# A change to a kernel

A Trainium2 kernel in raw Bass. Each change is traced through the code before it is run; then its result is given, and at the end why.

## The inputs

From the reference program:

~~~python
kernel_name = 'mk_gps_d1_gnn_r32_6f88d7'
~~~

The reference program's inputs, by name, type and shape:

~~~text
x: float32 [625, 256]
src: int32 [20625]
dst: int32 [20625]
edge_attr_64: float32 [20625, 64]
L0_gnn_Wn: float32 [3, 256, 256]
L0_gnn_bn: float32 [3, 256]
L0_gnn_We: float32 [3, 64, 256]
L0_gnn_be: float32 [3, 256]
L0_gnn_Wc: float32 [3, 512, 256]
L0_gnn_bc: float32 [3, 256]
L0_gnn_gamma: float32 [3, 256]
L0_gnn_beta: float32 [3, 256]
L0_mix_t: float32 [4]
L0_mix_w_qkv: float32 [256, 384]
L0_mix_mem_kv: float32 [2, 4, 32, 4]
L0_mix_w_out: float32 [128, 256]
L0_mix_b_out: float32 [256]
L0_mix_g_out: float32 [256]
L0_mix_g_pre: float32 [256]
L0_ffn_w1s: float32 [255, 256]
L0_ffn_b1s: float32 [255]
L0_ffn_w2s: float32 [255, 256, 256]
L0_ffn_b2s: float32 [255, 256]
~~~

## The kernel

This version passes the check below. Parts that the changes do not touch are left out, as marked.

~~~python
import numpy as np
import concourse.bass as bass
from concourse import mybir
from contextlib import ExitStack
F32 = mybir.dt.float32
BF16 = mybir.dt.bfloat16
F16 = mybir.dt.float16
I32 = mybir.dt.int32
ALU = mybir.AluOpType
ACT = mybir.ActivationFunctionType
AX = mybir.AxisListType
N = 625
D = 256
TP = 128
NT = 5
R = NT * TP
LAST = N - 4 * TP
DE = 64
EC = DE + 2
EP = 125
EB = 2 * EP
NB = 83
EG = 6
NG = -(-NB // EG)
HR = 7
ED = 3
IDLE = 256
WX = 11
JX = WX * NT
BD = 92
E_AT = 7 * 512
E_CUT = 512 - WX + 1
E_TAIL = 6 * 512 + (N - 6 * BD) * NT
NL = 3
H, DH, MEM = 4, 32, 4
HID = H * DH
LEVELS = 8
NODES = 2 ** LEVELS - 1
LEAVES = 2 ** (LEVELS - 1)
WIN = 64
NW = 10
RING = 64
PAIRS = RING // 2
EARLY = 25
NS = 16
HEAD = 8
NLHS = 5
SUM_BANKS = (0, 1, 2, 3, 5, 6)
NSEC = 4
RU = 12
EPS_LN = 1e-5
EPS_NORM = 1e-12
SORTED = range(1, LEVELS)
ORDER = (6, 3, 1, 4, 7, 2, 5)
PLACE = {l: t for t, l in enumerate(ORDER)}
FIXED = {l: [n for n in range(2 ** l) if n < HEAD or n % 2] for l in SORTED}
MOVED = {l: 2 ** l - len(FIXED[l]) for l in SORTED}
UNITS = {l: MOVED[l] + NW - 1 for l in SORTED}
BASE = {l: sum(UNITS[m] for m in ORDER[:PLACE[l]]) for l in SORTED}
BASE2 = {l: sum(len(FIXED[m]) for m in ORDER[:PLACE[l]]) for l in SORTED}
PAIR0 = {l: sum(2 ** (m - 1) for m in ORDER[:PLACE[l]]) for l in SORTED}
U = sum(UNITS.values())
U2 = sum(len(f) for f in FIXED.values())
COLS = {l: slice(BASE[l], BASE[l] + UNITS[l]) for l in SORTED}
RR = 7
PMT_AT = ((7, 66), (2, 7), (2, 8), (5, 8), (5, 12))
HALF = ((0, 512), (512, R))
LG_AT = ((5, 0), (5, NODES), (6, 0), (6, NODES), (7, 0))
B2_AT = tuple([(1, k) for k in range(2, 9)] + [(2, k) for k in range(4, 7)])
UPPER = [(l, k) for l in ORDER for k in range(UNITS[l]) if k < len(FIXED[l]) or (l, k) in B2_AT]
UP = {lk: n for n, lk in enumerate(UPPER)}
UP_FIXED = [UP[l, k] for l in ORDER for k in range(len(FIXED[l]))]
Z2_AT = ((4, 0), (7, 0), (5, 0), (4, D), (7, D))
TOP_V = (NW - 1) * WIN * 1025
TOP_PE = (RING - 1) * 4096 + (NW - 1) * D
TOP_E = 4095 * 4097
class Chain:
    def __init__(self, eng, sem):
        self.eng, self.sem, self.n = eng, sem, 0
    def __call__(self, ins):
        ins.then_inc(self.sem, 1)
        self.n += 1
    def wait(self):
        self.eng.wait_ge(self.sem, self.n)
def rows(i):
    return TP if i < NT - 1 else LAST
def graph_layer(nc, x, src, dst, edge, Wn, bn, We, be, Wc, bc, gamma, beta, w_qkv, mem_kv, w_out, b_out, g_out,
                g_pre, w1s, b1s, w2s, b2s, out):
    ctx = ExitStack()
    with ctx:
        def sem(name):
            return ctx.enter_context(nc.semaphore(name))
        def sb(name, shape, dt=F32):
            return ctx.enter_context(nc.sbuf_tensor(name, shape, dt))
        def part(region, at, p, *dims):
            n = int(np.prod(dims))
            names = "abcd"[:len(dims)]
            flat = region[0:p, at:at + n]
            if len(dims) == 1:
                return flat
            return flat.rearrange(f"p ({' '.join(names)}) -> p {' '.join(names)}", **dict(zip(names, dims)))
        def part16(region, at, p, dt, *dims):
            n = int(np.prod(dims))
            names = "abcd"[:len(dims)]
            flat = region[0:p, at:at + n // 2].bitcast(dt)
            if len(dims) == 1:
                return flat
            return flat.rearrange(f"p ({' '.join(names)}) -> p {' '.join(names)}", **dict(zip(names, dims)))
        xin = sb("xin", [128, NT, D])
        acc = sb("acc", [128, NT, D])
        vecT = sb("vecT", [128, 2, 13])
        vec_b = sb("vec_b", [128, 4 * D])
# ... lines 113 to 117 left out
        ident = sb("ident", [128, 128])
        ones = sb("ones", [128, 128])
# ... lines 120 to 122 left out
        iota = sb("iota", [128, R], F16)
        row0 = sb("row0", [128, 1])
# ... lines 125 to 147 left out
        row65 = sb("row65", [128, 1])
        cols = sb("cols", [128, NT, LEVELS])
        colp = sb("colp", [128, NT, LEVELS, 3], BF16)
        colr = sb("colr", [128, NT, LEVELS])
        count = sb("count", [128, 1])
        rank = sb("rank", [128, NT])
        rowid = sb("rowid", [128, NT])
        Fw = sb("Fw", [NW - 1, LEVELS])
        Mw = sb("Mw", [NW - 1, LEVELS])
        Ow = sb("Ow", [NW - 1, LEVELS])
        Hw = sb("Hw", [NW - 1, LEVELS])
        nid = sb("nid", [128, U])
        tab_pe = sb("tab_pe", [1, U], I32)
        tab_v = sb("tab_v", [1, U], I32)
        reg = sb("reg", [128, 25768 + 11800])
        reg_r = reg[:, 0:25768]
        reg_q = reg[:, 25768:]
# ... lines 165 to 204 left out
        AT = part(reg_q, 0, 128, NT, R)
# ... lines 206 to 210 left out
        ET = part(reg_q, 7680, 66, R)
# ... lines 212 to 222 left out
        Pm = part16(reg_q, 8920, 128, BF16, NT, R)
# ... lines 224 to 228 left out
        xin_flat = xin[:, :, :].rearrange("p t d -> p (t d)")
# ... lines 230 to 239 left out
        xs = [part(reg_q, 7000 + b * 2 * R, 128, 2, R) for b in range(2)]
        lhs = part(reg_w, 4672, 128, NLHS, 2, WIN)
        lhs2 = part(reg_q, 9560, 128, NLHS, 2, WIN)
        consts = part(reg_q, 10200, 128, D)
        acc2 = part(reg_w, 2880, 128, NW * D // 2)
        second = part(reg_w, 4160, 128, NSEC, D // 2)
        rank_row = vec_b[:, 0:R]
        rdiag = part(xin_flat, 640, 128, NT, TP)
        PmT = part(reg, 0, 128, NT, R)
        os_ = part(reg_q, 7680, 128, NT, D)
        fin = part(reg_q, 8960, 128, NT, D)
        ps = ctx.enter_context(nc.psum_tensor("ps", [128, 8, 512], F32))
        ps_flat = ps[:, :, :].rearrange("p b c -> p (b c)")
        lg_pairs = ps[:, 5:7, 0:2 * NODES].rearrange("p b (t n) -> p b t n", t=2)
        in_idx, in_x, in_vec, in_we, in_bc, in_wq, in_mkv, in_wo, in_w1s, in_late = (
            sem(n) for n in ("in_idx", "in_x", "in_vec", "in_we", "in_bc", "in_wq", "in_mkv", "in_wo", "in_w1s",
                             "in_late"))
        in_w = [sem(f"in_w{l}") for l in range(NL)]
        in_ed = [sem(f"in_ed{b}") for b in range(ED)]
        in_ring = [sem(f"in_ring{b}") for b in range(NS)]
        s_out = sem("stored")
        v_chain, s_chain, g_chain = sem("v_chain"), sem("s_chain"), sem("g_chain")
        x_pad, made = sem("x_pad"), sem("made")
        MADE = {n: i + 1 for i, n in enumerate((
            "ident", "lhs", "e65", "ones", "thr", "iota", "below", "row0", "kk", "ones_b", "zeros_b", "bd",
            "er_ones", "rowid", "row65"))}
        idx_ready, p_idx, idx_T, tabs_e = sem("idx_ready"), sem("p_idx"), sem("idx_T"), sem("tabs_e")
        p_vec, lhs_cols, p_we, s_we = sem("p_vec"), sem("lhs_cols"), sem("p_we"), sem("s_we")
        p_wnT, s_wnT, p_raug, s_raug, p_w12, s_w12 = (sem(n) for n in (
            "p_wnT", "s_wnT", "p_raug", "s_raug", "p_w12", "s_w12"))
        var_r, s_rstd, xn_ready, p_xnT, s_hT, wq_ready = (sem(n) for n in (
            "var_r", "s_rstd", "xn_ready", "p_xnT", "s_hT", "wq_ready"))
        ss_ready, s_nrm, s16_ready, p_qkv, s_qkv = (sem(n) for n in ("ss_ready", "s_nrm", "s16_ready", "p_qkv", "s_qkv"))
        p_att, v_mkv, v_km, v_sub, s_exp = (sem(n) for n in ("p_att", "v_mkv", "v_km", "v_sub", "s_exp"))
        P_ATT = {n: i + 1 for i, n in enumerate(("mkv", "kT", "kmax", "context", "sums", "qT", "values"))}
# ... lines 275 to 281 left out
        AT_V = {b: n + 1 for n, b in enumerate((0, "heads", 2, 4, 6))}
        AT_S = {b: n + 1 for n, b in enumerate((1, 3, 5))}
# ... lines 284 to 291 left out
        colp_ready, tabs_u, pool_tabs, below_ready = (sem(n) for n in ("colp_ready", "tabs_u", "pool_tabs", "below_ready"))
        TABS = {n: i + 1 for i, n in enumerate(("steps", "nodes", "addresses"))}
        p_sort, s_sort, p_rows, s_rows, p_spread, spread_read, xs_ready = (sem(n) for n in (
            "p_sort", "s_sort", "p_rows", "s_rows", "p_spread", "spread_read", "xs_ready"))
        lhs_full, used, lhs2_full, used2, cleared, added = (sem(n) for n in (
            "lhs_full", "used", "lhs2_full", "used2", "cleared", "added"))
        rdiag_ready, p_rr, s_rr, g_PmT, os_ready, p_fin, fin_ready = (sem(n) for n in (
            "rdiag_ready", "p_rr", "s_rr", "g_PmT", "os_ready", "p_fin", "fin_ready"))
        def loads_of(p):
            return (in_ring[p % NS], 16 * (p // NS + 1))
        def level_of(p):
            return [l for l in ORDER if PAIR0[l] <= p][-1]
        def last_step(p):
            l = level_of(p)
            if MOVED[l] == 0:
                return BASE[l] + UNITS[l]
            return BASE[l] + max(p - PAIR0[l] + 6, HEAD + 1)
        def blocks(g):
            return range(g * EG, min((g + 1) * EG, NB))
        def registers(ap, engine, top):
            _, values = nc.values_load_multi_w_load_instructions(
                ap, engines=[engine], min_val=0, max_val=top,
                skip_runtime_bounds_check_because="tables of columns that are clamped where they are made")
            return values
        def within(value, top):
            return nc.s_assert_within(value, 0, top,
                                      skip_runtime_bounds_check_because="fields of packed tables, clamped where they are made")
        block = ctx.enter_context(nc.Block())
        def edge_group(e, g):
            to, sem_ = raw[:, g % ED, :].rearrange("p (b c) -> p b c", b=EG), in_ed[g % ED]
            n = len(blocks(g)) - (g == NG - 1)
            frm = edge[g * EG * EB:(g * EG + n) * EB, :].rearrange("(b p c) f -> p b (c f)", p=EP, c=2)
            e.dma_start(to[0:112, 0:n, :], frm[0:112]).then_inc(sem_, 16)
            e.dma_start(to[112:EP, 0:n, :], frm[112:EP]).then_inc(sem_, 16)
            if g == NG - 1:
                last = edge[(NB - 1) * EB:(NB - 1) * EB + EP, :]
                e.dma_start(to[0:63, n, 0:DE], last[0:EP:2]).then_inc(sem_, 16)
                e.dma_start(to[63:EP, n, 0:DE], last[1:EP:2]).then_inc(sem_, 16)
        def raw_loaded(g):
            return (in_ed[g % ED], 32 * (g // ED + 1) + (32 if g == NG - 1 else 0))
        def at_bank(b):
            d0, d1 = (b * BD + (WX - 1 if b else 0)), min((b + 1) * BD, N)
            o = (d0 - b * BD) * NT
            return (AT[:, :, d0:d1].rearrange("p t d -> p d t"),
                    ps[:, b, o:o + (d1 - d0) * NT].rearrange("p (d t) -> p d t", t=NT))
        @block.sync
        def _(e):
            for j, v in ((1, dst), (0, src)):
                cut = (NB - 1) * EB
                e.dma_start(idxi[0:NB - 1, j, :], v[0:cut].rearrange("(g e) -> g e", e=EB)).then_inc(in_idx, 16)
                for h in range(2):
                    e.dma_start(idxi[NB - 1:NB, j, h * EP:(h + 1) * EP], v[cut:cut + EP].unsqueeze(0)).then_inc(in_idx, 16)
            e.dma_start(we, We.rearrange("l p d -> p l d")).then_inc(in_we, 16)
            for l in range(NL):
                e.dma_start(wn[:, :, l, :], Wn[l].rearrange("(k p) d -> p k d", p=128)).then_inc(in_w[l], 16)
                e.dma_start(wc[:, :, l, :], Wc[l].rearrange("(k p) d -> p k d", p=128)).then_inc(in_w[l], 16)
                edge_group(e, l)
            e.dma_start(wo, w_out).then_inc(in_wo, 16)
            e.dma_start(bout_b[:, :], b_out.partition_broadcast(128)).then_inc(in_wo, 16)
            e.dma_start(gout_b[:, :], g_out.partition_broadcast(128)).then_inc(in_wo, 16)
            e.dma_start(w1[:, 0, :], w1s[0:128, :]).then_inc(in_w1s, 16)
            e.dma_start(w1[0:127, 1, :], w1s[128:NODES, :]).then_inc(in_w1s, 16)
            for g in range(NL, NG):
                if g >= ED:
                    e.wait_ge(er_ready, g - ED + 1)
                edge_group(e, g)
            e.dma_start(gamma_b[:, :], gamma[NL - 1].partition_broadcast(128)).then_inc(in_late, 16)
            e.dma_start(beta_b[:, :], beta[NL - 1].partition_broadcast(128)).then_inc(in_late, 16)
            e.dma_start(b1_b[:, :], b1s.partition_broadcast(128)).then_inc(in_late, 16)
            e.dma_start(b2t[:, 0, :], b2s[0:128, :]).then_inc(in_late, 16)
            e.dma_start(b2t[0:127, 1, :], b2s[128:NODES, :]).then_inc(in_late, 16)
            e.dma_start(w_root[:, :, :], w2s[0].rearrange("(k p) d -> p k d", p=128)).then_inc(in_late, 16)
            def pair(p):
                l = level_of(p)
                n0 = 2 ** l - 1 + 2 * (p - PAIR0[l])
                e.dma_start(ring[:, p % PAIRS, :].rearrange("p (n c) -> p n c", n=2),
                            w2s[n0:n0 + 2].rearrange("n (p k) d -> p n (k d)", p=128)
                            ).then_inc(in_ring[p % NS], 16)
            e.wait_ge(edges_end, 1)
            e.wait_ge(s_w1T, 1)
            for p in range((NODES - 1) // 2):
                if p == 23:
                    e.wait_ge(l_y, NT)
                if p == EARLY:
                    e.wait_ge(v_rank, 1)
                    e.wait_ge(x_rest, 4)
                    e.wait_ge(g_gw, 1)
                    e.wait_ge(s_root, NT)
                if p == EARLY + 5:
                    e.wait_ge(colp_ready, 1)
                    e.wait_ge(s_gwT, NT)
                if p >= NS:
                    e.wait_ge(*loads_of(p - NS))
                if p >= PAIRS:
                    e.wait_ge(used, last_step(p - PAIRS))
                pair(p)
            out_v = out[0:4 * TP, :].rearrange("(t p) d -> p t d", p=TP)
            for i in range(NT - 1):
                e.wait_ge(fin_ready, i + 1)
                e.dma_start(out_v[:, i, :], fin[:, i, :]).then_inc(s_out, 16)
            e.wait_ge(fin_ready, NT)
            e.dma_start(out[4 * TP:4 * TP + 112, :], fin[0:112, NT - 1, :]).then_inc(s_out, 16)
            e.dma_start(out[4 * TP + 112:N, :], fin[112:LAST, NT - 1, :]).then_inc(s_out, 16)
            e.wait_ge(s_out, 16 * (NT + 1))
        @block.gpsimd
        def _(e):
            c = Chain(e, g_chain)
            e.memset(xin[96:128, NT - 1, :], 0.0).then_inc(x_pad, 1)
            e.wait_ge(x_pad, 1)
            c(e.memset(ident[:, :], 0.0))
            c.wait()
            e.affine_select(out=ident[:, :], in_=ident[:, :], compare_op=ALU.not_equal, fill=1.0, base=0,
                            pattern=[[-1, 128]], channel_multiplier=1).then_inc(made, 1)
            c(e.memset(lhs_e, 0.0))
            e.memset(lhs_n, 0.0).then_inc(made, 1)
            c(e.memset(e65, 0.0))
            c.wait()
            e.memset(e65[:, 65:66], 1.0).then_inc(made, 1)
            e.memset(ones[:, :], 1.0).then_inc(made, 1)
            c(e.iota(thr[:, 0:6], [[BD, 6]], base=BD, channel_multiplier=0, allow_small_or_imprecise_dtypes=True))
            e.memset(thr[:, 6:7], float(E_CUT)).then_inc(made, 1)
            e.iota(iota[:, :], [[1, R]], base=0, channel_multiplier=0,
                   allow_small_or_imprecise_dtypes=True).then_inc(made, 1)
            c(e.memset(below[:, :], 1.0))
            c.wait()
            e.affine_select(out=below[:, :], in_=below[:, :], compare_op=ALU.is_gt, fill=0.0, base=0,
                            pattern=[[1, 128]], channel_multiplier=-1).then_inc(made, 1)
            e.iota(row0[:, :], [[0, 1]], base=0, channel_multiplier=1,
                   allow_small_or_imprecise_dtypes=True).then_inc(made, 1)
# ... lines 421 to 434 left out
            for h in range(H):
# ... lines 436 to 438 left out
                    c.wait()
                else:
                    ins.then_inc(made, 1)
            e.wait_ge(made, MADE["bd"])
            c(e.memset(er[:, 2 * NB - 1, 0:DE], 0.0))
            e.memset(er[:, :, DE:EC], 1.0).then_inc(made, 1)
            for w in range(NT):
                ins = e.tensor_scalar(rowid[:, w:w + 1], row0[:, :], float(w * TP), None, ALU.add)
                if w < NT - 1:
                    c(ins)
                else:
                    ins.then_inc(made, 1)
            e.tensor_scalar(row65[:, :], row0[:, :], DE + 0.5, None, ALU.is_gt).then_inc(made, 1)
            e.wait_ge(xn_ready, NT)
            e.wait_ge(wq_ready, 2)
            e.tensor_tensor(xin[:, :, :], xin[:, :, :], acc[:, :, :], ALU.add).then_inc(g_xx, 1)
            e.wait_ge(acc_ready, 1)
            c(e.memset(sel, 1.0))
# ... lines 457 to 460 left out
            e.affine_select(out=sel, in_=sel, compare_op=ALU.is_ge, fill=0.0, base=2,
                            pattern=[[3, LEVELS], [0, 128]], channel_multiplier=-1).then_inc(pool_tabs, 1)
            c(e.memset(tab_v[:, :], 0))
            c(e.memset(below_f, 1.0))
            c.wait()
            e.affine_select(out=below_f, in_=below_f, compare_op=ALU.is_gt, fill=0.0, base=0,
                            pattern=[[1, 128]], channel_multiplier=-1).then_inc(below_ready, 1)
            for l in SORTED:
                ins = e.memset(first[:, COLS[l]], float(2 * PAIR0[l]))
# ... lines 470 to 498 left out
            for i in range(NT):
                e.wait_ge(s_root, i + 1)
                e.tensor_tensor(acc[:, i, :], acc[:, i, :], root[:, i, :], ALU.add).then_inc(g_acc, 1)
            c(e.memset(acc2, 0.0))
            e.wait_ge(tabs_u, TABS["addresses"])
            c.wait()
            for n, (l, k) in enumerate(UPPER):
# ... lines 506 to 509 left out
                if n >= 1:
                    e.wait_ge(added, n)
                if k < len(FIXED[l]):
                    to = acc2[:, bass.ds(within(offs[k % RU] >> 10, (NW - 1) * WIN) * (D // 2 // WIN), D // 2)]
                    e.tensor_tensor(to, to, second[:, (BASE2[l] + k) % NSEC, :], ALU.add).then_inc(added, 1)
                else:
                    i, half = divmod(B2_AT.index((l, k)), 2)
                    to = acc[half * WIN:(half + 1) * WIN, i, :]
                    e.tensor_tensor(to, to, consts[half * WIN:(half + 1) * WIN, :], ALU.add).then_inc(added, 1)
        @block.scalar
        def _(e):
            c = Chain(e, s_chain)
            e.dma_start(xin[:, 0:NT - 1, :], x[0:4 * TP, :].rearrange("(t p) d -> p t d", p=TP)).then_inc(in_x, 16)
            e.wait_ge(x_pad, 1)
            e.dma_start(xin[0:112, NT - 1, :], x[4 * TP:4 * TP + 112, :]).then_inc(in_x, 16)
            e.dma_start(xin[112:LAST, NT - 1, :], x[4 * TP + 112:N, :]).then_inc(in_x, 16)
            e.dma_start(vrow[12:13, :], g_pre.unsqueeze(0)).then_inc(in_vec, 16)
            for r, v in enumerate((bn, be, gamma, beta)):
                e.dma_start(vrow[3 * r:3 * r + 3, :], v).then_inc(in_vec, 16)
            e.dma_start(wq, w_qkv.rearrange("(k p) d -> p k d", p=128)).then_inc(in_wq, 16)
            e.dma_start(mkv[:, :, :], mem_kv.rearrange("s h d m -> (h d) s m")).then_inc(in_mkv, 16)
            e.dma_start(bcr, bc.unsqueeze(0)).then_inc(in_bc, 16)
            def features(g):
                if g == 0:
                    e.wait_ge(made, MADE["er_ones"])
                e.wait_ge(*raw_loaded(g))
                n = 2 * len(blocks(g)) - (g == NG - 1)
                e.copy(er[:, 2 * g * EG:2 * g * EG + n, 0:DE],
                       raw[:, g % ED, 0:n * DE].rearrange("p (n f) -> p n f", f=DE)).then_inc(er_ready, 1)
            def wn_T(l):
                e.wait_ge(p_wnT, l + 1)
                e.copy(WnT[:, l % 2, :, :], ps[:, 5, :].rearrange("p (f k) -> p f k", f=2)).then_inc(s_wnT, 1)
            def raug(l):
                e.wait_ge(p_raug, l + 1)
                e.copy(rhs_aug[:, l, :], ps[0:66, 6, 0:D]).then_inc(s_raug, 1)
            def w12(l):
                for k in range(2):
                    e.wait_ge(p_w12, 2 * l + k + 1)
                    e.copy(W12[:, k, l, :], ps[:, 4 + 3 * k, :]).then_inc(s_w12, 1)
            def z2_first(i):
                e.wait_ge(l_z2, i + 1)
                e.copy(z2_0[:, i, :], ps[:, Z2_AT[i][0], Z2_AT[i][1]:Z2_AT[i][1] + D]).then_inc(l_z2e, 1)
# ... lines 552 to 616 left out
            def at_part(b):
                at_to, at_frm = at_bank(b)
                e.copy(at_to, at_frm).then_inc(at_ready_s, 1)
            def c_part(n):
                c0, c1 = HALF[n]
                e.wait_ge(p_c, n + 1)
                e.copy(c_row[:, c0:c1], ps[:, 7, 0:c1 - c0]).then_inc(c_ready, 1)
# ... lines 624 to 634 left out
                def relu(i):
                    e.wait_ge(l_t, l * NT + i + 1)
                    for k in range(2):
                        ins = e.activation(hT[:, k, i * TP:(i + 1) * TP], ps[:, 5 + i % 3, k * TP:(k + 1) * TP], ACT.Relu,
                                           bias=vecT[:, k, 9 + l:10 + l], scale=vecT[:, k, 6 + l:7 + l])
                        if k == 0:
                            c(ins)
                        else:
                            ins.then_inc(l_hT, 1)
# ... lines 644 to 651 left out
            def cut(q, n, frm):
                i0, i1 = (0, NT - 1, NT)[n:n + 2]
                e.copy(xp[:, q, i0:i1, :], frm[:, i0:i1, :]).then_inc(x_cut, 1)
            e.wait_ge(l_r, NL * NT + 1)
            e.activation(rstd[:, 0:NT - 1], rv[:, 1, 0:NT - 1], ACT.Sqrt).then_inc(l_sq, 1)
            def x_T(i):
                e.wait_ge(p_xnT, NT + i + 1)
                e.copy(hT[:, :, i * TP:(i + 1) * TP],
                       ps[:, i, 0:2 * TP].rearrange("p (k t) -> p k t", k=2)).then_inc(s_hT, 1)
# ... lines 661 to 686 left out
            def sorted_tokens(m):
                k, (c0, c1) = m // 2, HALF[m % 2]
                e.wait_ge(p_sort, m + 1)
                e.copy(xsT[:, k, c0:c1], ps[:, m, 0:c1 - c0]).then_inc(s_sort, 1)
            sorted_tokens(0)
            sorted_tokens(1)
            e.wait_ge(p_rows, 1)
            c(e.copy(leaf_rows[:, 0:512], ps[0:3 * LEVELS, 5, :]))
            e.copy(leaf_rows[:, 512:R], ps[0:3 * LEVELS, 6, 0:R - 512]).then_inc(s_rows, 1)
            for n, (c0, c1) in enumerate(HALF):
                e.wait_ge(p_spread, n + 1)
                e.copy(nleaf[:, c0:c1], ps[:, (4, 7)[n], 0:c1 - c0]).then_inc(spread_read, 1)
            sorted_tokens(2)
            sorted_tokens(3)
            e.wait_ge(g_acc, NT)
            for i in range(NT):
                e.wait_ge(p_gwT, i + 1)
                c(e.copy(gwT[:, 0, i * TP:(i + 1) * TP], ps[:, (7, 2)[i % 2], 0:TP]))
                e.copy(gwT[0:127, 1, i * TP:(i + 1) * TP], ps[0:127, (7, 2)[i % 2], TP:2 * TP]).then_inc(s_gwT, 1)
            for n, (l, k) in enumerate(UPPER):
                e.wait_ge(used2, n + 1)
                bank = SUM_BANKS[n % len(SUM_BANKS)]
                if k < len(FIXED[l]):
                    b = BASE2[l] + k
                    if b >= NSEC:
                        e.wait_ge(added, UP_FIXED[b - NSEC] + 1)
                    c(e.copy(second[0:64, b % NSEC, :], ps[64:128, bank, 0:D // 2]))
                    e.copy(second[64:128, b % NSEC, :], ps[64:128, bank, D // 2:D]).then_inc(cleared, 1)
                else:
                    j = B2_AT.index((l, k))
                    if j >= 2:
                        e.wait_ge(added, UP[B2_AT[j - 2]] + 1)
                    e.copy(consts[j % 2 * WIN:(j % 2 + 1) * WIN, :], ps[64:128, bank, 0:D]).then_inc(cleared, 1)
                if (l, k) == (RR, 12):
                    e.wait_ge(p_rr, 1)
                    e.copy(rank_row[:, 0:4 * TP], ps[:, 7, :]).then_inc(s_rr, 1)
                if (l, k) == (RR, 17):
                    e.wait_ge(p_rr, 2)
                    e.copy(rank_row[:, 4 * TP:], ps[:, 7, 0:TP]).then_inc(s_rr, 1)
        @block.vector
        def _(e):
            c = Chain(e, v_chain)
            e.wait_ge(in_x, 48)
            for i in range(NT):
                c(e.bn_stats(stats[:, i, :], xin[:, i, :]))
# ... lines 732 to 910 left out
            def at_part(b):
                at_to, at_frm = at_bank(b)
                e.tensor_copy(at_to, at_frm).then_inc(at_ready, 1)
# ... lines 914 to 925 left out
            def times_share(l, i):
                if l > 0:
                    e.wait_ge(l_hT, (l - 1) * NT + i + 1)
                tile = slice(i * TP, (i + 1) * TP)
                e.tensor_tensor(hTc[:, :, tile], hT[:, :, tile], c_row[:, tile].unsqueeze(1).broadcast_to([128, 2, TP]),
                                ALU.mult).then_inc(hc_ready, 1)
# ... lines 932 to 962 left out
            def tile_end(i):
                e.wait_ge(g_y, i + 1)
                e.scalar_tensor_tensor(out=acc[:, i, :], in0=y[:, i, :], scalar=0.0, in1=acc[:, i, :], op0=ALU.max,
                                       op1=ALU.add).then_inc(x1_ready, 1)
                e.wait_ge(x1_ready, i + 1)
                c(e.bn_stats(stats[:, i, :], acc[:, i, :]))
            def norm_end(i0, i1):
                c.wait()
                for i in range(i0, i1):
                    c(e.bn_aggr(mv[:, i, :], stats[:, i, :]))
                c.wait()
                c(e.tensor_scalar(rv[:, 0, i0:i1], mv[:, i0:i1, 1], EPS_LN, None, ALU.add))
                c.wait()
                e.reciprocal(rv[:, 1, i0:i1], rv[:, 0, i0:i1]).then_inc(l_r, 1)
                e.wait_ge(l_sq, NL * NT + (1 if i0 == 0 else 2))
                for i in range(i0, i1):
                    e.tensor_scalar(xf[:, i, :], acc[:, i, :], mv[:, i, 0:1], rstd[:, i:i + 1], ALU.subtract,
                                    ALU.mult).then_inc(xn_ready, 1)
# ... lines 981 to 1080 left out
            def level_rows(t, n):
                c0, c1 = HALF[n]
                if n == 0:
                    if t > 1:
                        e.wait_ge(lhs_full, BASE[ORDER[t - 1]])
                        e.wait_ge(lhs2_full, BASE2[ORDER[t - 1]])
                    c(e.tensor_scalar(nrow[:, t % 2 * R:(t % 2 + 1) * R], nleaf, LEVELS - 1 - ORDER[t], None,
                                      ALU.logical_shift_right))
                e.wait_ge(p_spread, 2 * t + n + 3)
                e.tensor_tensor(xs[t % 2][:, :, c0:c1], xsT[:, :, c0:c1],
                                ps[:, 5 + n if t == 0 else 7, 0:c1 - c0].unsqueeze(1).broadcast_to([128, 2, c1 - c0]),
                                ALU.mult).then_inc(spread_read, 1)
            def masked(to, t, off, node):
                nodes = nrow[:, t % 2 * R:(t % 2 + 1) * R]
                return e.scalar_tensor_tensor(out=to, in0=nodes[:, bass.ds(off, WIN)].unsqueeze(1).broadcast_to([128, 2, WIN]),
                                              scalar=node, in1=xs[t % 2][:, :, bass.ds(off, WIN)], op0=ALU.is_equal,
                                              op1=ALU.mult)
            e.wait_ge(s_sort, 4)
            level_rows(0, 0)
            level_rows(0, 1)
            for t, l in enumerate(ORDER):
                e.wait_ge(spread_read, 2 * t + 4)
                c.wait()
                for k in range(UNITS[l]):
                    u = BASE[l] + k
                    if u % RU == 0:
                        offs = registers(tab_v[0:1, u:min(u + RU, U)], mybir.EngineType.DVE, TOP_V)
                    if u >= NLHS:
                        e.wait_ge(used, u - NLHS + 1)
                    masked(lhs[:, u % NLHS, :, :], t, within(offs[u % RU] & 1023, (NW - 1) * WIN), nid[:, u:u + 1]
                           ).then_inc(lhs_full, 1)
# ... lines 1112 to 1115 left out
                        masked(lhs2[:, b % NLHS, :, :], t, within(offs[u % RU] >> 10, (NW - 1) * WIN), float(FIXED[l][k])
                               ).then_inc(lhs2_full, 1)
                    if k == 3 and t < len(ORDER) - 1:
                        level_rows(t + 1, 0)
                    if k == 6 and t < len(ORDER) - 1:
                        level_rows(t + 1, 1)
                    if k == 8 and l == RR:
                        e.tensor_tensor(rdiag, ident[:, :].unsqueeze(1).broadcast_to([128, NT, TP]),
                                        rank[:, :].unsqueeze(2).broadcast_to([128, NT, TP]), ALU.mult
                                        ).then_inc(rdiag_ready, 1)
                    if (l, k) in PMT_AT:
                        w = PMT_AT.index((l, k))
                        e.wait_ge(s_rr, 2)
                        e.wait_ge(made, MADE["rowid"])
                        e.wait_ge(used, last_step(PAIRS * 3 + 3))
                        e.tensor_scalar(PmT[:, w, :], rank_row, rowid[:, w:w + 1], None, ALU.is_equal).then_inc(g_PmT, 1)
            e.wait_ge(used, U)
            e.wait_ge(added, len(UPPER))
            moved = ps_flat[0:WIN, 0:2 * NT * D].rearrange("p (j h d) -> p j h d", j=NT, h=2)
            fixed = acc2.rearrange("p (j h d) -> p j h d", j=NT, h=2)
            for j in (slice(0, 1), slice(1, NT)):
                for h in range(2):
                    for q in range(2):
                        cols_q = slice(q * D // 2, (q + 1) * D // 2)
                        e.tensor_tensor(os_[h * WIN:(h + 1) * WIN, j, cols_q], moved[:, j, h, cols_q],
                                        fixed[q * WIN:(q + 1) * WIN, j, h, :], ALU.add).then_inc(os_ready, 1)
            for i in range(NT):
                e.wait_ge(p_fin, i + 1)
                e.tensor_tensor(fin[:, i, :], ps[:, (5, 6, 7, 0, 1)[i], 0:D], acc[:, i, :], ALU.add).then_inc(fin_ready, 1)
        @block.tensor
        def _(e):
            def mm(to, lhsT, rhs, start, stop):
                return e.matmul(to, lhsT, rhs, start=start, stop=stop, skip_group_check=True)
            def tr(to, frm, k):
                return e.transpose(to, frm, ident[0:k, 0:k])
            def keep_busy(bank, n):
                for _ in range(n):
                    mm(ps[:, bank, :], zeros_b[:, 0:128], zeros_b[:, :], False, False)
            e.wait_ge(made, MADE["ident"])
            e.wait_ge(in_we, 16)
            for l in range(NL):
# ... lines 1157 to 1163 left out
            def wn_T(l):
                e.wait_ge(in_w[l], 32)
                if l > 0:
                    e.wait_ge(s_wnT, l)
                for f in range(2):
                    for k in range(2):
                        ins = tr(ps[:, 5, f * 256 + k * 128:f * 256 + (k + 1) * 128], wn[:, k, l, f * 128:(f + 1) * 128], 128)
                ins.then_inc(p_wnT, 1)
# ... lines 1172 to 1184 left out
            def w12(l):
                e.wait_ge(s_wnT, l + 1)
                for k in range(2):
                    if l == 0:
                        e.wait_ge(s_we, 1)
                    else:
                        e.wait_ge(s_w12, 2 * l + k - 1)
                    for half in range(2):
                        for f in range(2):
                            ins = mm(ps[:, 4 + 3 * k, half * D:(half + 1) * D], WnT[:, l % 2, f, k * 128:(k + 1) * 128],
                                     wc[:, 2 * half + f, l, :], f == 0, f == 1)
                    ins.then_inc(p_w12, 1)
# ... lines 1197 to 1265 left out
            def z2_first(i):
                b, o = Z2_AT[i]
                if i >= 3:
                    e.wait_ge(l_z2e, i - 2)
                for k in range(2):
                    ins = mm(ps[:, b, o:o + D], hT[:, k, i * TP:(i + 1) * TP], W12[:, k, 0, D:2 * D], k == 0, k == 1)
                ins.then_inc(l_z2, 1)
# ... lines 1273 to 1319 left out
            def h_w2(l, tiles):
                for i in tiles:
                    e.wait_ge(l_hT, (l - 1) * NT + i + 1)
                    for k in range(2):
                        ins = mm(ps[:, i, 0:D], hT[:, k, i * TP:(i + 1) * TP], W12[:, k, l, D:2 * D], k == 0, k == 1)
                    ins.then_inc(l_z2, 1)
            def own(l, i):
                e.wait_ge(hc_ready, l * NT + i + 1)
                for k in range(2):
                    mm(ps[:, i, 0:D], hTc[:, k, i * TP:(i + 1) * TP], W12[:, k, l, 0:D], l > 0 and k == 0, False)
                return mm(ps[:, i, 0:D], ET[:, i * TP:(i + 1) * TP], rhs_aug[:, l, :], False, l == 0)
            def around(l, i):
                for j in range(NT):
                    ins = mm(ps[:, i, 0:D], AT[:, j, i * TP:(i + 1) * TP], (z2 if l else z2_0)[:, j, :], l == 0 and j == 0,
                             l > 0 and j == NT - 1)
                return ins
            def back(l, i):
                e.wait_ge(l_xh, l * NT + i + 1)
                if i >= 3:
                    e.wait_ge(l_hT, l * NT + i - 2)
                for k in range(2):
                    ins = tr(ps[:, 5 + i % 3, k * TP:(k + 1) * TP], xhat[:, i, k * 128:(k + 1) * 128], 128)
                ins.then_inc(l_t, 1)
            def share_row(n):
                c0, c1 = HALF[n]
                return mm(ps[:, 7, 0:c1 - c0], row65[DE:EC, 0:1].broadcast_to([2, 128]), ET[DE:EC, c0:c1], True, True)
# ... lines 1346 to 1384 left out
            def x_T(i):
                e.wait_ge(xn_ready, NT + i + 1)
                for k in range(2):
                    ins = tr(ps[:, i, k * TP:(k + 1) * TP], xf[:, i, k * 128:(k + 1) * 128], 128)
                ins.then_inc(p_xnT, 1)
            def logits(i):
                b, o = LG_AT[i]
                e.wait_ge(s_hT, NT + i + 1)
                for k in range(2):
                    ins = mm(ps[:, b, o:o + NODES], hT[:, k, i * TP:(i + 1) * TP], w1T[:, k, 0:NODES], False, k == 1)
                ins.then_inc(p_lg, 1)
# ... lines 1396 to 1432 left out
            def sort_tokens(k, i):
                e.wait_ge(v_Pm, i + 1)
                for q in range(3):
                    for n, (c0, c1) in enumerate(HALF):
                        ins = mm(ps[:, 2 * k + n, 0:c1 - c0], xp[:, q, i, k::2], Pm[:, i, c0:c1],
                                 q == 0 and i == 0, q == 2 and i == NT - 1)
                if i == NT - 1:
                    ins.then_inc(p_sort, 2)
# ... lines 1441 to 1451 left out
            def spread(t, n):
                c0, c1 = HALF[n]
                if t > 0:
                    e.wait_ge(spread_read, 2 * t + n + 2)
                if t == 1:
                    e.wait_ge(s_gwT, NT)
                mm(ps[:, (4, 7)[n] if t < 0 else 5 + n if t == 0 else 7, 0:c1 - c0], sel[:, ORDER[t] if t >= 0 else 0, :],
                   leaf_rows[:, c0:c1], True, True).then_inc(p_spread, 1)
            for i in range(NT):
                sort_tokens(1, i)
# ... lines 1462 to 1465 left out
                    for t in (-1, 0):
                        for n in range(2):
                            spread(t, n)
            e.wait_ge(tabs_u, TABS["steps"])
            mm(ps[:, 6, 128:128 + 2 * U], ones_b[0:NW - 1, :], cmp.rearrange("p f u -> p (f u)"), True, True
               ).then_inc(p_pre, 1)
            e.wait_ge(g_gw, 1)
            e.wait_ge(spread_read, 2)
            e.wait_ge(s_sort, 3)
            for i in range(NT):
                if i >= 2:
                    e.wait_ge(s_gwT, i - 1)
                tr(ps[:, (7, 2)[i % 2], 0:TP], onpath[:, i, 0:128], 128)
                tr(ps[0:127, (7, 2)[i % 2], TP:2 * TP], onpath[:, i, 128:NODES], 128).then_inc(p_gwT, 1)
            e.wait_ge(s_sort, 4)
            e.wait_ge(s_gwT, 4)
            for b in range(5):
                mm(ps[:, b, :], zeros_b[:, 0:128], zeros_b[:, :], True, True)
            e.wait_ge(tabs_u, TABS["addresses"])
            for t, l in enumerate(ORDER):
                for k in range(UNITS[l]):
                    u = BASE[l] + k
                    if u % RU == 0:
                        at = registers(tab_pe[0:1, u:min(u + RU, U)], mybir.EngineType.PE, TOP_PE)
                    if k == 1 and t == PLACE[RR] + 1:
                        e.wait_ge(s_rr, 2)
                    if k == 1 and t < len(ORDER) - 1:
                        spread(t + 1, 0)
                    if k == 4 and t < len(ORDER) - 1:
                        spread(t + 1, 1)
                    second = k < len(FIXED[l])
                    node = [min(HEAD + 2 * j, 2 ** l - 1) if MOVED[l] else 2 ** l - 1 for j in (k - 1, k)]
# ... lines 1498 to 1503 left out
                    if (l, k) in UP:
# ... lines 1505 to 1508 left out
                        if up in (4, 5):
                            e.wait_ge(spread_read, up - 1)
                    e.wait_ge(lhs_full, u + 1)
                    at_w = within(at[u % RU] & 4095, (NW - 1) * D)
                    at_n = within(at[u % RU] >> 12, RING - 1) * (2 * D)
                    for h in range(2):
# ... lines 1515 to 1520 left out
                        elif consts_of is not None:
                            e.wait_ge(s_gwT, NT)
                            n = 128 - h
                            ins2 = mm(ps[64:128, bank, 0:D], gwT[0:n, h, consts_of * WIN:(consts_of + 1) * WIN],
                                      b2t[0:n, h, :], h == 0, h == 1)
                    ins.then_inc(used, 1)
                    if (l, k) in UP:
                        ins2.then_inc(used2, 1)
                    if l == RR and k in (9, 14):
                        n = (9, 14).index(k)
                        e.wait_ge((rdiag_ready, s_rr)[n], 1)
                        mm(ps[:, 7, 0:(4 * TP, TP)[n]], ones[:, :],
                           rdiag[:, 4 * n:4 + n, :].rearrange("p t n -> p (t n)"), True, True).then_inc(p_rr, 1)
            e.wait_ge(s_rr, 2)
            e.wait_ge(g_PmT, NT)
            def unsort(i, w):
                ins = mm(ps[:, (5, 6, 7, 0, 1)[i], 0:D], PmT[:, w, i * TP:(i + 1) * TP], os_[:, w, :], w == 0, w == NT - 1)
                if w == NT - 1:
                    ins.then_inc(p_fin, 1)
            for w in range(NT):
                e.wait_ge(os_ready, 8 if w else 4)
                if w == 1:
                    unsort(NT - 1, 0)
                for i in range(NT if w else NT - 1):
                    unsort(i, w)
_INS = ["x", "src", "dst", "edge_attr_64", "L0_gnn_Wn", "L0_gnn_bn", "L0_gnn_We", "L0_gnn_be", "L0_gnn_Wc", "L0_gnn_bc",
        "L0_gnn_gamma", "L0_gnn_beta", "L0_mix_w_qkv", "L0_mix_mem_kv", "L0_mix_w_out", "L0_mix_b_out",
        "L0_mix_g_out", "L0_mix_g_pre", "L0_ffn_w1s", "L0_ffn_b1s", "L0_ffn_w2s", "L0_ffn_b2s"]
def kernel(**inputs):
    import numpy as _np
    import concourse.bacc as _bacc
# ... lines 1552 to 1555 left out
    for name in _INS:
        a = _np.ascontiguousarray(inputs[name])
        arrays[f"in_{name}_dram"] = a
        args.append(nc.dram_tensor(f"in_{name}_dram", a.shape, _mybir.dt.from_np(a.dtype), kind="ExternalInput").ap())
    out = nc.dram_tensor("out_0_dram", (N, D), F32, kind="ExternalOutput").ap()
# ... lines 1561 to 1564 left out
~~~

## The check

Each version is built for the chip and then run in the instruction-level simulator with its race detector on. The run must end, and the outputs must be finite and agree with the reference within bounds. A version can fail by a data race, a semaphore race, a deadlock, NaN or inf, wrong values, a read of memory that it has not written, or a refusal by the build. The simulator fills memory that was never written with NaN and refuses most reads of bytes that still belong to an earlier tile.

## Change 1, to the kernel above

~~~diff
--- before.py
+++ after.py
@@ -62,8 +62,6 @@
 U = sum(UNITS.values())
 U2 = sum(len(f) for f in FIXED.values())
 COLS = {l: slice(BASE[l], BASE[l] + UNITS[l]) for l in SORTED}
-RR = 7
-PMT_AT = ((7, 66), (2, 7), (2, 8), (5, 8), (5, 12))
 HALF = ((0, 512), (512, R))
 LG_AT = ((5, 0), (5, NODES), (6, 0), (6, NODES), (7, 0))
 B2_AT = tuple([(1, k) for k in range(2, 9)] + [(2, k) for k in range(4, 7)])
@@ -151,7 +149,9 @@
         colr = sb("colr", [128, NT, LEVELS])
         count = sb("count", [128, 1])
         rank = sb("rank", [128, NT])
-        rowid = sb("rowid", [128, NT])
+        ids = sb("ids", [128, NT, 2], BF16)
+        tokp = sb("tokp", [128, NT, 2])
+        token = sb("token", [128, NT], I32)
         Fw = sb("Fw", [NW - 1, LEVELS])
         Mw = sb("Mw", [NW - 1, LEVELS])
         Ow = sb("Ow", [NW - 1, LEVELS])
@@ -243,11 +243,7 @@
         consts = part(reg_q, 10200, 128, D)
         acc2 = part(reg_w, 2880, 128, NW * D // 2)
         second = part(reg_w, 4160, 128, NSEC, D // 2)
-        rank_row = vec_b[:, 0:R]
-        rdiag = part(xin_flat, 640, 128, NT, TP)
-        PmT = part(reg, 0, 128, NT, R)
         os_ = part(reg_q, 7680, 128, NT, D)
-        fin = part(reg_q, 8960, 128, NT, D)
         ps = ctx.enter_context(nc.psum_tensor("ps", [128, 8, 512], F32))
         ps_flat = ps[:, :, :].rearrange("p b c -> p (b c)")
         lg_pairs = ps[:, 5:7, 0:2 * NODES].rearrange("p b (t n) -> p b t n", t=2)
@@ -262,7 +258,7 @@
         x_pad, made = sem("x_pad"), sem("made")
         MADE = {n: i + 1 for i, n in enumerate((
             "ident", "lhs", "e65", "ones", "thr", "iota", "below", "row0", "kk", "ones_b", "zeros_b", "bd",
-            "er_ones", "rowid", "row65"))}
+            "er_ones", "ids", "row65"))}
         idx_ready, p_idx, idx_T, tabs_e = sem("idx_ready"), sem("p_idx"), sem("idx_T"), sem("tabs_e")
         p_vec, lhs_cols, p_we, s_we = sem("p_vec"), sem("lhs_cols"), sem("p_we"), sem("s_we")
         p_wnT, s_wnT, p_raug, s_raug, p_w12, s_w12 = (sem(n) for n in (
@@ -295,8 +291,7 @@
             "p_sort", "s_sort", "p_rows", "s_rows", "p_spread", "spread_read", "xs_ready"))
         lhs_full, used, lhs2_full, used2, cleared, added = (sem(n) for n in (
             "lhs_full", "used", "lhs2_full", "used2", "cleared", "added"))
-        rdiag_ready, p_rr, s_rr, g_PmT, os_ready, p_fin, fin_ready = (sem(n) for n in (
-            "rdiag_ready", "p_rr", "s_rr", "g_PmT", "os_ready", "p_fin", "fin_ready"))
+        p_tok, s_tok, tokens, s_acc, os_ready = (sem(n) for n in ("p_tok", "s_tok", "tokens", "s_acc", "os_ready"))
         def loads_of(p):
             return (in_ring[p % NS], 16 * (p // NS + 1))
         def level_of(p):
@@ -385,14 +380,12 @@
                 if p >= PAIRS:
                     e.wait_ge(used, last_step(p - PAIRS))
                 pair(p)
-            out_v = out[0:4 * TP, :].rearrange("(t p) d -> p t d", p=TP)
-            for i in range(NT - 1):
-                e.wait_ge(fin_ready, i + 1)
-                e.dma_start(out_v[:, i, :], fin[:, i, :]).then_inc(s_out, 16)
-            e.wait_ge(fin_ready, NT)
-            e.dma_start(out[4 * TP:4 * TP + 112, :], fin[0:112, NT - 1, :]).then_inc(s_out, 16)
-            e.dma_start(out[4 * TP + 112:N, :], fin[112:LAST, NT - 1, :]).then_inc(s_out, 16)
-            e.wait_ge(s_out, 16 * (NT + 1))
+            e.wait_ge(added, UP[B2_AT[-1]] + 1)
+            e.dma_start(out[0:4 * TP, :].rearrange("(t p) d -> p t d", p=TP), acc[:, 0:NT - 1, :]).then_inc(s_acc, 16)
+            e.dma_start(out[4 * TP:4 * TP + 112, :], acc[0:112, NT - 1, :]).then_inc(s_acc, 16)
+            e.dma_start(out[4 * TP + 112:N, :], acc[112:LAST, NT - 1, :]).then_inc(s_acc, 16)
+            e.wait_ge(s_acc, 48)
+            e.wait_ge(s_out, 16 * NT)
         @block.gpsimd
         def _(e):
             c = Chain(e, g_chain)
@@ -442,12 +435,10 @@
             e.wait_ge(made, MADE["bd"])
             c(e.memset(er[:, 2 * NB - 1, 0:DE], 0.0))
             e.memset(er[:, :, DE:EC], 1.0).then_inc(made, 1)
-            for w in range(NT):
-                ins = e.tensor_scalar(rowid[:, w:w + 1], row0[:, :], float(w * TP), None, ALU.add)
-                if w < NT - 1:
-                    c(ins)
-                else:
-                    ins.then_inc(made, 1)
+            c(e.iota(ids[:, :, 0], [[0, NT]], base=0, channel_multiplier=1, allow_small_or_imprecise_dtypes=True))
+            c.wait()
+            e.iota(ids[:, :, 1], [[TP, NT]], base=0, channel_multiplier=0,
+                   allow_small_or_imprecise_dtypes=True).then_inc(made, 1)
             e.tensor_scalar(row65[:, :], row0[:, :], DE + 0.5, None, ALU.is_gt).then_inc(made, 1)
             e.wait_ge(xn_ready, NT)
             e.wait_ge(wq_ready, 2)
@@ -516,6 +507,12 @@
                     i, half = divmod(B2_AT.index((l, k)), 2)
                     to = acc[half * WIN:(half + 1) * WIN, i, :]
                     e.tensor_tensor(to, to, consts[half * WIN:(half + 1) * WIN, :], ALU.add).then_inc(added, 1)
+            e.wait_ge(tokens, 1)
+            e.wait_ge(s_acc, 48)
+            for j in range(NT):
+                e.wait_ge(os_ready, 4 * (j // 2 + 1))
+                e.indirect_dma_start(out[:, :], bass.IndirectOffsetOnAxis(token[:, j:j + 1], 0), os_[:, j, :], None,
+                                     bounds_check=N - 1, oob_is_err=False, compute_op=ALU.add).then_inc(s_out, 16)
         @block.scalar
         def _(e):
             c = Chain(e, s_chain)
@@ -698,6 +695,8 @@
                 e.copy(nleaf[:, c0:c1], ps[:, (4, 7)[n], 0:c1 - c0]).then_inc(spread_read, 1)
             sorted_tokens(2)
             sorted_tokens(3)
+            e.wait_ge(p_tok, 1)
+            e.copy(tokp[:, :, :].rearrange("p t q -> p (t q)"), ps[:, 4, 0:2 * NT]).then_inc(s_tok, 1)
             e.wait_ge(g_acc, NT)
             for i in range(NT):
                 e.wait_ge(p_gwT, i + 1)
@@ -717,12 +716,6 @@
                     if j >= 2:
                         e.wait_ge(added, UP[B2_AT[j - 2]] + 1)
                     e.copy(consts[j % 2 * WIN:(j % 2 + 1) * WIN, :], ps[64:128, bank, 0:D]).then_inc(cleared, 1)
-                if (l, k) == (RR, 12):
-                    e.wait_ge(p_rr, 1)
-                    e.copy(rank_row[:, 0:4 * TP], ps[:, 7, :]).then_inc(s_rr, 1)
-                if (l, k) == (RR, 17):
-                    e.wait_ge(p_rr, 2)
-                    e.copy(rank_row[:, 4 * TP:], ps[:, 7, 0:TP]).then_inc(s_rr, 1)
         @block.vector
         def _(e):
             c = Chain(e, v_chain)
@@ -1098,6 +1091,7 @@
             e.wait_ge(s_sort, 4)
             level_rows(0, 0)
             level_rows(0, 1)
+            e.wait_ge(p_tok, 1)
             for t, l in enumerate(ORDER):
                 e.wait_ge(spread_read, 2 * t + 4)
                 c.wait()
@@ -1119,29 +1113,19 @@
                         level_rows(t + 1, 0)
                     if k == 6 and t < len(ORDER) - 1:
                         level_rows(t + 1, 1)
-                    if k == 8 and l == RR:
-                        e.tensor_tensor(rdiag, ident[:, :].unsqueeze(1).broadcast_to([128, NT, TP]),
-                                        rank[:, :].unsqueeze(2).broadcast_to([128, NT, TP]), ALU.mult
-                                        ).then_inc(rdiag_ready, 1)
-                    if (l, k) in PMT_AT:
-                        w = PMT_AT.index((l, k))
-                        e.wait_ge(s_rr, 2)
-                        e.wait_ge(made, MADE["rowid"])
-                        e.wait_ge(used, last_step(PAIRS * 3 + 3))
-                        e.tensor_scalar(PmT[:, w, :], rank_row, rowid[:, w:w + 1], None, ALU.is_equal).then_inc(g_PmT, 1)
+                    if t == 1 and k == 8:
+                        e.wait_ge(s_tok, 1)
+                        e.tensor_tensor(token[:, :], tokp[:, :, 0], tokp[:, :, 1], ALU.add).then_inc(tokens, 1)
             e.wait_ge(used, U)
             e.wait_ge(added, len(UPPER))
             moved = ps_flat[0:WIN, 0:2 * NT * D].rearrange("p (j h d) -> p j h d", j=NT, h=2)
             fixed = acc2.rearrange("p (j h d) -> p j h d", j=NT, h=2)
-            for j in (slice(0, 1), slice(1, NT)):
+            for j in (slice(0, 2), slice(2, 4), slice(4, NT)):
                 for h in range(2):
                     for q in range(2):
                         cols_q = slice(q * D // 2, (q + 1) * D // 2)
                         e.tensor_tensor(os_[h * WIN:(h + 1) * WIN, j, cols_q], moved[:, j, h, cols_q],
                                         fixed[q * WIN:(q + 1) * WIN, j, h, :], ALU.add).then_inc(os_ready, 1)
-            for i in range(NT):
-                e.wait_ge(p_fin, i + 1)
-                e.tensor_tensor(fin[:, i, :], ps[:, (5, 6, 7, 0, 1)[i], 0:D], acc[:, i, :], ALU.add).then_inc(fin_ready, 1)
         @block.tensor
         def _(e):
             def mm(to, lhsT, rhs, start, stop):
@@ -1469,8 +1453,13 @@
             e.wait_ge(tabs_u, TABS["steps"])
             mm(ps[:, 6, 128:128 + 2 * U], ones_b[0:NW - 1, :], cmp.rearrange("p f u -> p (f u)"), True, True
                ).then_inc(p_pre, 1)
+            e.wait_ge(spread_read, 2)
+            e.wait_ge(made, MADE["ids"])
+            for j in range(NT):
+                for i in range(NT):
+                    ins = mm(ps[:, 4, 2 * j:2 * j + 2], Pm[:, i, j * TP:(j + 1) * TP], ids[:, i, :], i == 0, i == NT - 1)
+            ins.then_inc(p_tok, 1)
             e.wait_ge(g_gw, 1)
-            e.wait_ge(spread_read, 2)
             e.wait_ge(s_sort, 3)
             for i in range(NT):
                 if i >= 2:
@@ -1479,6 +1468,7 @@
                 tr(ps[0:127, (7, 2)[i % 2], TP:2 * TP], onpath[:, i, 128:NODES], 128).then_inc(p_gwT, 1)
             e.wait_ge(s_sort, 4)
             e.wait_ge(s_gwT, 4)
+            e.wait_ge(s_tok, 1)
             for b in range(5):
                 mm(ps[:, b, :], zeros_b[:, 0:128], zeros_b[:, :], True, True)
             e.wait_ge(tabs_u, TABS["addresses"])
@@ -1487,8 +1477,6 @@
                     u = BASE[l] + k
                     if u % RU == 0:
                         at = registers(tab_pe[0:1, u:min(u + RU, U)], mybir.EngineType.PE, TOP_PE)
-                    if k == 1 and t == PLACE[RR] + 1:
-                        e.wait_ge(s_rr, 2)
                     if k == 1 and t < len(ORDER) - 1:
                         spread(t + 1, 0)
                     if k == 4 and t < len(ORDER) - 1:
@@ -1526,23 +1514,6 @@
                     ins.then_inc(used, 1)
                     if (l, k) in UP:
                         ins2.then_inc(used2, 1)
-                    if l == RR and k in (9, 14):
-                        n = (9, 14).index(k)
-                        e.wait_ge((rdiag_ready, s_rr)[n], 1)
-                        mm(ps[:, 7, 0:(4 * TP, TP)[n]], ones[:, :],
-                           rdiag[:, 4 * n:4 + n, :].rearrange("p t n -> p (t n)"), True, True).then_inc(p_rr, 1)
-            e.wait_ge(s_rr, 2)
-            e.wait_ge(g_PmT, NT)
-            def unsort(i, w):
-                ins = mm(ps[:, (5, 6, 7, 0, 1)[i], 0:D], PmT[:, w, i * TP:(i + 1) * TP], os_[:, w, :], w == 0, w == NT - 1)
-                if w == NT - 1:
-                    ins.then_inc(p_fin, 1)
-            for w in range(NT):
-                e.wait_ge(os_ready, 8 if w else 4)
-                if w == 1:
-                    unsort(NT - 1, 0)
-                for i in range(NT if w else NT - 1):
-                    unsort(i, w)
 _INS = ["x", "src", "dst", "edge_attr_64", "L0_gnn_Wn", "L0_gnn_bn", "L0_gnn_We", "L0_gnn_be", "L0_gnn_Wc", "L0_gnn_bc",
         "L0_gnn_gamma", "L0_gnn_beta", "L0_mix_w_qkv", "L0_mix_mem_kv", "L0_mix_w_out", "L0_mix_b_out",
         "L0_mix_g_out", "L0_mix_g_pre", "L0_ffn_w1s", "L0_ffn_b1s", "L0_ffn_w2s", "L0_ffn_b2s"]
~~~

### Trace

1. Hunks in order.
 - Constants: `RR`, `PMT_AT` go.
 - SBUF: `rowid` goes; `ids` [128,5,2] BF16, `tokp` [128,5,2] F32 and `token` [128,5] I32 come. Views `rank_row`, `rdiag`, `PmT`, `fin` go.
 - `MADE`: "rowid" becomes "ids". Semaphores `rdiag_ready, p_rr, s_rr, g_PmT, p_fin, fin_ready` go; `p_tok, s_tok, tokens, s_acc` come.
 - Sync: `acc` is stored into `out` (`s_acc`), then waits on `s_acc` and `s_out`.
 - Pool: two iotas fill `ids`; five indirect accumulating DMAs write `out`.
 - Scalar: copies bank 4 into `tokp`; the `s_rr` copies go.
 - Vector: waits `p_tok`, makes `token`, builds `os_` in three slices; PmT and fin work goes.
 - Tensor: 25 matmuls into bank 4; a moved `spread_read` wait; a new `s_tok` wait; the rank and unsort matmuls go.

2. `ids`. `e.iota(ids[:, :, 0], [[0, NT]], base=0, channel_multiplier=1)` gives p; the second gives 0, 128, 256, 384, 512. All are exact in bf16. The first is chained and `c.wait()` precedes the second, whose increment is number 14 of `made`, the place of "ids" in the tuple (13 is "er_ones", 15 is `row65`). PE waits `made >= 14`, which covers both. `row65` still reads `row0`, made as number 8 and behind `made >= 12`.

3. Token matmuls. `mm(ps[:, 4, 2*j:2*j+2], Pm[:, i, j*TP:(j+1)*TP], ids[:, i, :], i == 0, i == NT-1)`: contraction over the 128 tokens of tile i, output partition = sorted position in tile j, two columns. At j=0 columns 0:2, j=2 columns 4:6, j=4 columns 8:10. Orientation: `sort_tokens` uses `Pm[:, i, c0:c1]` as moving operand with columns as sorted positions, so here partitions become positions, and column 0 sums p, column 1 sums 128·i. Both operands are bf16 and the output fp32.
 Does a later j's start destroy an earlier j? The Trainium skill's PSUM page says `first_mm` clears bits, not data, over the bank; group j is finished before j+1 starts, so its data stay.

4. Bank 4. Its earlier user is `spread(-1, 0)`, read by Scalar into `nleaf` with `spread_read` 1. PE waits `spread_read >= 2`. Could Vector's `level_rows(0, n)` supply those? It stands behind `s_sort >= 4`, and Scalar's fourth sort copy comes after both `nleaf` copies, so the first two increments are Scalar's. Next writer of bank 4: the zeroing loop `for b in range(5)`, now behind `s_tok >= 1`, which the copy of `ps[:, 4, 0:2*NT]` raises. The gwT transposes between use banks 7 and 2. No collision remains on bank 4.

5. Is `Pm` alive for the 25 reads? It covers reg_q 8920 to 10520. xs[0] is 7000 to 8280, xs[1] 8280 to 9560, lhs2 9560 to 10200, consts 10200 to 10456. Vector's `level_rows(0, ...)` writes xs[0] only, clear of `Pm`, before `e.wait_ge(p_tok, 1)`. lhs2 (t=0) and xs[1] (`level_rows(1, 0)` at t=0, k=3) come after that wait. consts is written by Scalar after its own `p_tok` wait. os_ (7680 to 8960) comes at `used >= U`. `nrow` is written before the wait and its place is left out; no guess is made.

6. Deadlock. Vector at `p_tok` needs PE past `tabs_u` steps, `spread_read >= 2` and `made`; these rest on Scalar copies and on work placed before Vector's loop. Scalar at `p_tok` has done the sort and nleaf copies PE wants. Formerly Scalar waited for `p_gwT`, which already lay behind `tabs_u` steps on PE, so the new wait adds no new producer. PE's `s_tok` wait needs only that Scalar copy. `p_sort` is raised before the token matmuls, so `sorted_tokens(3)` cannot hang on them. No cycle closes.

7. `token`. `if t == 1 and k == 8`: ORDER[1] is 3; FIXED[3] has all 8 nodes, MOVED 0, UNITS 9, so k runs 0 to 8 and the branch runs exactly once. It waits `s_tok`, adds two SBUF views on equal partitions, and writes I32. Values up to 639 are exact in fp32.

8. Removed waits. `s_rr` protected bank 7 between rank matmuls and spreads; both rank matmuls and copies are gone, and `spread(t, n)` keeps `spread_read >= 2t+n+2`. The `used` wait guarding PmT over the ring goes with PmT. `fin_ready` and `p_fin` have no printed waiter left. No printed line still uses `RR`.

9. `acc` store. ORDER puts 1 at place 2 and 2 at place 5, so the last B2 entry (2,6) is the latest of them in `UPPER`. Pool waits `added >= n` before each step, so `UP[(2,6)]+1` means all ten adds into `acc` are complete. Later UPPER steps are fixed ones and write `acc2`. Vector no longer reads `acc` at the end. The three DMAs total 48 on `s_acc`, and both waiters want the full 48, so no partial count is trusted. Rows: 512 + 112 + 1 = 625.

10. `os_`. Slices 0:2, 2:4, 4:5 with four ops each: `os_ready` 4, 8, 12. Pool waits 4*(j//2+1): j=0,1 want 4; j=2,3 want 8; j=4 wants 12. Every tile is complete before its DMA. Partition h*64+w of tile j is the sorted position matching `token[:, j]`. `moved` is banks 0 to 4 (2560 columns), behind `used >= U`.

11. Scatter. Accumulation is issued from Pool, as the Trainium skill's DMA page requires. `token` is behind `tokens >= 1`; plain stores to `out` are behind `s_acc >= 48`, so the adds land on written bytes. Could two of the five in flight hit the same row? That page warns that overlapping accumulates and repeated indices lose additions. Columns of `Pm` are one-hot if ranks form a permutation of 640, and then the tokens are distinct; pads give 625 to 639, dropped by `bounds_check=N - 1` with `oob_is_err=False`. The lines making `rank` and `Pm` are left out. If pads had no column they would yield token 0 with a repeat; printed lines do not show that. All five destination patterns are `out[:, :]`, with nothing ordering one DMA after another; the rows really touched are disjoint, and a detector that charged the whole tensor would object, which the Trainium skill does not say.

12. End: Sync waits `s_out >= 80`, the full sum of five DMAs, so the run ends with every add landed. SBUF growth is 60 bytes per partition before padding; the total cannot be formed.

13. Weighing. No certain fault is found. The riskiest access is the set of five unordered accumulates on `out`, closed by distinct token rows and the bounds check; next is `Pm` under lhs2 and xs[1], closed by Vector's `e.wait_ge(p_tok, 1)`. The forecast is a pass, with a data race on `out` or wrong values from repeated tokens as the remaining risks.

Verdict before the run: it passes the check (chance of passing: 76 in 100).

### Result

The version passed the check. It also gave the right result on a Trainium2 chip.

## Why change 1 passed

A near version failed with a data race:

~~~text
RaceCondition: Single-core race (core 0)
WRITE(reg) without proper synchronization with prior op READ(reg) which is PE instruction #971, but this WRITE is only synchronized with PE instructions through #968.
Prior Instruction I-11809 :  PE Matmult out=[dt.float32@ps_set+2048:[[4096, 128], [1, 2]]] in=[dt.bfloat16@ids_set+4:[[10, 128], [1, 2]], dt.bfloat16@reg_set+70656:[[75136, 128], [1, 128]]] start_tensor_calc=False stop_tensor_calc=False tile_size=(128, 128) tile_position=(0, 0) 
[cut]
~~~

From that version to this one:

~~~diff
--- before.py
+++ after.py
@@ -1092,4 +1092,5 @@
             level_rows(0, 0)
             level_rows(0, 1)
+            e.wait_ge(p_tok, 1)
             for t, l in enumerate(ORDER):
                 e.wait_ge(spread_read, 2 * t + 4)
~~~

The easiest place to break is `Pm`, at `reg_q` 8920 to 10520, which the 25 token matmuls now read late. `lhs2` (9560 to 10200) and `xs[1]` (8280 to 9560) lie on the same bytes. Vector's `e.wait_ge(p_tok, 1)`, ahead of its level loop, holds both writes until the last token matmul, `ins.then_inc(p_tok, 1)`, completes.

The near version lacks exactly that line. The operands of I-11809 decode from the code: `ps_set+2048` is bank 4 column 0, so j=0; `ids_set+4` is i=2. With `reg_q` starting at bf16 element 51536 and `Pm` at 69376, `reg_set+70656` is 1280 elements in, which is `Pm[:, 2, 0:128]`, `reg_q` 9560 to 9624. That is the start of `lhs2` slot 0 (9560 to 9688). The message is cut before the writer, so it is likely Vector's first `masked(lhs2[...])`, which had no later PE wait than #968 to rest on.

The rule comes from the code's overlapping views and the message: separate engines are ordered only through a semaphore. The Trainium skill's overview agrees.

The five accumulating DMAs also held in the run and on the chip.

The trace in hindsight. The forecast was right. Step 5 decided it: it placed `Pm`, `xs[1]`, `lhs2` and `consts` by offset and found the `p_tok` waits of Vector and Scalar, the first being the very line the near version lacks. Not one step is false. Step 13 ranked the scatter above this overlap; the near run shows the overlap to be a real race once the line goes. Step 5 left `nrow` open, and step 11 left open the one-hot columns of `Pm`, both resting on left-out lines; step 11 also left open how the detector treats five DMAs on `out[:, :]`. The pass settles these doubts for this input and checker; the right result on the chip supports distinct token rows there.

To carry over. When a change adds a late read of a buffer whose bytes are reused under other view names, lay out the views by offset and check that each engine writing an overlapping view waits for the last new read.
